# Deep-and-cross ranking network: embedding gather, cross terms, three-layer MLP, sigmoid

A Trainium2 kernel in raw Bass, and a series of changes to it. Each change is traced through the code, then its result is given.

The kernel handles 2048 rows in 16 tiles of 128: GpSimd gathers embedding rows into two `x_buf` buffers, the Tensor engine transposes them and runs three dense layers, and the three cross vectors and the first `D` entries of `out_w` ride along as four extra columns of `w1`. Every matmul operand of the dense layers is split into a rounded float32r part `hi` and a remainder `lo`, and `three_passes` adds hi·hi, hi·lo and lo·hi in PSUM. The weights arrive in 18 loads on the sync queue; the Scalar engine's `split_hi` makes `hi` and the Vector engine's `split_lo` makes `lo`, 15 loads among the groups of the first tile and the three `LATE` loads after it. The eight PSUM banks are `l1_bank` (three), `l2_bank`, `x_bank` (two) and `h_bank` (two). All ordering between engines is by hand-counted semaphores such as `hi_split`, `weights_split`, `xT_ready` and `h1T_ready`.

## The reference

~~~python
import numpy as np
import jax
import jax.numpy as jnp
def _softmax(x, axis=-1):
    return jax.nn.softmax(x, axis=axis)
def _gelu(x):
    return jax.nn.gelu(x, approximate=True)
def _silu(x):
    return jax.nn.silu(x)
def _sigmoid(x):
    return jax.nn.sigmoid(x)
def _layernorm(x, axis=-1, eps=1e-05):
    m = jnp.mean(x, axis=axis, keepdims=True)
    v = jnp.var(x, axis=axis, keepdims=True)
    return (x - m) / jnp.sqrt(v + eps)
def _scatter_add(tgt, idx, src, axis=0):
    return tgt.at[idx].add(src)
def _segment_sum(src, seg, n):
    return jax.ops.segment_sum(src, seg, n)
kernel_name = 'mk_rec_standalone_d1_rec_r8_72999e'
def setup_inputs(seed: int=0):
    np.random.seed(seed)
    _w = jnp.asarray
    def _rec_inputs():
        import jax
        import jax.numpy as jnp
        _rk = jax.random.key(seed)
        r_ids = jnp.stack([jax.random.randint(jax.random.fold_in(jax.random.fold_in(_rk, 1), 0), (2048,), 449, 999945, jnp.int32), jax.random.randint(jax.random.fold_in(jax.random.fold_in(_rk, 1), 1), (2048,), 18, 999839, jnp.int32), jax.random.randint(jax.random.fold_in(jax.random.fold_in(_rk, 1), 2), (2048,), 611, 999903, jnp.int32), jax.random.randint(jax.random.fold_in(jax.random.fold_in(_rk, 1), 3), (2048,), 200, 999716, jnp.int32), jax.random.randint(jax.random.fold_in(jax.random.fold_in(_rk, 1), 4), (2048,), 1, 999701, jnp.int32), jax.random.randint(jax.random.fold_in(jax.random.fold_in(_rk, 1), 5), (2048,), 64, 999919, jnp.int32), jax.random.randint(jax.random.fold_in(jax.random.fold_in(_rk, 1), 6), (2048,), 28, 999409, jnp.int32), jax.random.randint(jax.random.fold_in(jax.random.fold_in(_rk, 1), 7), (2048,), 49, 999881, jnp.int32), jax.random.randint(jax.random.fold_in(jax.random.fold_in(_rk, 1), 8), (2048,), 81, 999921, jnp.int32), jax.random.randint(jax.random.fold_in(jax.random.fold_in(_rk, 1), 9), (2048,), 341, 999959, jnp.int32), jax.random.randint(jax.random.fold_in(jax.random.fold_in(_rk, 1), 10), (2048,), 145, 999885, jnp.int32), jax.random.randint(jax.random.fold_in(jax.random.fold_in(_rk, 1), 11), (2048,), 1564, 999830, jnp.int32), jax.random.randint(jax.random.fold_in(jax.random.fold_in(_rk, 1), 12), (2048,), 427, 999549, jnp.int32), jax.random.randint(jax.random.fold_in(jax.random.fold_in(_rk, 1), 13), (2048,), 331, 999050, jnp.int32), jax.random.randint(jax.random.fold_in(jax.random.fold_in(_rk, 1), 14), (2048,), 3, 999906, jnp.int32), jax.random.randint(jax.random.fold_in(jax.random.fold_in(_rk, 1), 15), (2048,), 62, 999689, jnp.int32), jax.random.randint(jax.random.fold_in(jax.random.fold_in(_rk, 1), 16), (2048,), 30, 999653, jnp.int32), jax.random.randint(jax.random.fold_in(jax.random.fold_in(_rk, 1), 17), (2048,), 574, 999883, jnp.int32), jax.random.randint(jax.random.fold_in(jax.random.fold_in(_rk, 1), 18), (2048,), 275, 999449, jnp.int32), jax.random.randint(jax.random.fold_in(jax.random.fold_in(_rk, 1), 19), (2048,), 6, 999437, jnp.int32), jax.random.randint(jax.random.fold_in(jax.random.fold_in(_rk, 1), 20), (2048,), 171, 999767, jnp.int32), jax.random.randint(jax.random.fold_in(jax.random.fold_in(_rk, 1), 21), (2048,), 782, 999991, jnp.int32), jax.random.randint(jax.random.fold_in(jax.random.fold_in(_rk, 1), 22), (2048,), 11, 999726, jnp.int32), jax.random.randint(jax.random.fold_in(jax.random.fold_in(_rk, 1), 23), (2048,), 276, 999500, jnp.int32), jax.random.randint(jax.random.fold_in(jax.random.fold_in(_rk, 1), 24), (2048,), 29, 999909, jnp.int32), jax.random.randint(jax.random.fold_in(jax.random.fold_in(_rk, 1), 25), (2048,), 42, 124982, jnp.int32)], axis=1)
        return r_ids
    r_ids = _rec_inputs()
    def _L0_rec_setup():
        import jax, jax.numpy as jnp
        import numpy as np
        B, F, E, H = (512, 26, 64, 125000)
        D = F * E
        key = jax.random.key(seed)
        ks = jax.random.split(key, 12)
        s = 0.02
        return {'ids': jax.random.randint(ks[0], (B, F), 0, H), 'emb': jax.random.normal(ks[1], (H, E), jnp.float32) * s, 'cross_w': jax.random.normal(ks[2], (3, D), jnp.float32) * s, 'cross_b': jnp.zeros((3, D), jnp.float32), 'w1': jax.random.normal(ks[3], (D, 1024), jnp.float32) * s, 'b1': jnp.zeros((1024,), jnp.float32), 'w2': jax.random.normal(ks[4], (1024, 512), jnp.float32) * s, 'b2': jnp.zeros((512,), jnp.float32), 'w3': jax.random.normal(ks[5], (512, 256), jnp.float32) * s, 'b3': jnp.zeros((256,), jnp.float32), 'out_w': jax.random.normal(ks[6], (D + 256, 1), jnp.float32) * s, 'out_b': jnp.zeros((), jnp.float32)}
    _L0_rec_all = _L0_rec_setup()
    _L0_rec_in = {k: v for k, v in _L0_rec_all.items() if k in ('emb', 'cross_w', 'cross_b', 'w1', 'b1', 'w2', 'b2', 'w3', 'b3', 'out_w', 'out_b')}
    del _L0_rec_all
    return {'r_ids': r_ids, 'L0_rec_emb': _L0_rec_in['emb'], 'L0_rec_cross_w': _L0_rec_in['cross_w'], 'L0_rec_cross_b': _L0_rec_in['cross_b'], 'L0_rec_w1': _L0_rec_in['w1'], 'L0_rec_b1': _L0_rec_in['b1'], 'L0_rec_w2': _L0_rec_in['w2'], 'L0_rec_b2': _L0_rec_in['b2'], 'L0_rec_w3': _L0_rec_in['w3'], 'L0_rec_b3': _L0_rec_in['b3'], 'L0_rec_out_w': _L0_rec_in['out_w'], 'L0_rec_out_b': _L0_rec_in['out_b']}
def reference(r_ids, L0_rec_emb, L0_rec_cross_w, L0_rec_cross_b, L0_rec_w1, L0_rec_b1, L0_rec_w2, L0_rec_b2, L0_rec_w3, L0_rec_b3, L0_rec_out_w, L0_rec_out_b):
    import jax
    import jax.numpy as jnp
    def _L0_rec_ref(ids, emb, cross_w, cross_b, w1, b1, w2, b2, w3, b3, out_w, out_b):
        import jax, jax.numpy as jnp
        import numpy as np
        B, F, E, H = (512, 26, 64, 125000)
        D = F * E
        x0 = emb[ids].reshape(ids.shape[0], -1)
        x = x0
        for i in range(cross_w.shape[0]):
            s = x @ cross_w[i]
            x = x0 * s[:, None] + cross_b[i] + x
        h = jax.nn.relu(x0 @ w1 + b1)
        h = jax.nn.relu(h @ w2 + b2)
        h = jax.nn.relu(h @ w3 + b3)
        logit = jnp.concatenate([x, h], axis=1) @ out_w + out_b
        return jax.nn.sigmoid(logit)
    y = _L0_rec_ref(r_ids, L0_rec_emb, L0_rec_cross_w, L0_rec_cross_b, L0_rec_w1, L0_rec_b1, L0_rec_w2, L0_rec_b2, L0_rec_w3, L0_rec_b3, L0_rec_out_w, L0_rec_out_b)
    return y
_drawn_inputs = setup_inputs
def setup_inputs(seed=0):
    import zlib
    import numpy as np
    out = dict(_drawn_inputs(seed))
    spreads = {'L0_rec_cross_b': (0.0, 0.8),
     'L0_rec_b1': (0.0, 0.8),
     'L0_rec_b2': (0.0, 0.8),
     'L0_rec_b3': (0.0, 0.494)}
    factors = {'L0_rec_emb': 8.0,
     'L0_rec_cross_w': 8.0,
     'L0_rec_w1': 8.0,
     'L0_rec_w2': 8.0,
     'L0_rec_w3': 8.0}
    for name, (base, spread) in spreads.items():
        noise = np.random.default_rng([zlib.crc32(name.encode()), seed]).standard_normal(out[name].shape)
        drawn = base * np.exp(spread * noise) if base else spread * noise
        out[name] = jnp.asarray(drawn.astype(out[name].dtype))
    for name, factor in factors.items():
        out[name] = (out[name] * factor).astype(out[name].dtype)
    return out
~~~

## The kernel

This version passes the check below.

~~~python
import concourse.bass as bass
from concourse import mybir
from contextlib import ExitStack
def dcn_ranker_kernel(nc, r_ids, emb, cross_w, cross_b, w1, b1, w2, b2, w3, b3, out_w, out_b, out):
    F32 = mybir.dt.float32
    F32R = mybir.dt.float32r
    I32 = mybir.dt.int32
    ALU = mybir.AluOpType
    ACT = mybir.ActivationFunctionType
    P = 128
    B, F = r_ids.shape
    H, E = emb.shape
    D = F * E
    N1, N2, N3 = w1.shape[1], w2.shape[1], w3.shape[1]
    CROSS = cross_w.shape[0]
    TILES = B // P
    K1, K2, K3 = D // P, N1 // P, N2 // P
    VECS = CROSS + 1
    W1C = N1 + VECS
    FPK = P // E
    SIZES = [4, 4, 3, 2]
    NG = len(SIZES)
    GROUPS = [list(range(sum(SIZES[:g]), sum(SIZES[:g + 1]))) for g in range(NG)]
    assert sum(SIZES) == K1
    LAST_SIZES = [4, 4, 2, 1, 1, 1]
    LAST_GROUPS = [list(range(sum(LAST_SIZES[:g]), sum(LAST_SIZES[:g + 1]))) for g in range(len(LAST_SIZES))]
    assert sum(LAST_SIZES) == K1
    def groups(t):
        return LAST_GROUPS if t == TILES - 1 else GROUPS
    FIRST = GROUPS[0][-1] * FPK + FPK
    FINAL = LAST_GROUPS[3][0] * FPK
    assert FIRST % 8 == 0
    def checked(t, f):
        if t == 0:
            return f >= FIRST
        return f % 8 == 1 or t == TILES - 1 and f >= FINAL
    def fields(ks):
        return range(ks[0] * FPK, (ks[-1] + 1) * FPK)
    cut = -(-W1C // 3)
    cut += cut % 2
    PIECES = [(0, cut), (cut, W1C - (W1C - cut) // 2), (W1C - (W1C - cut) // 2, W1C)]
    assert all((b - a) % 2 == 0 and 256 <= b - a <= 512 for a, b in PIECES)
    HB = N1 // P // 2
    assert N1 % P == 0 and N2 == 4 * P and N3 <= 512 and NG % 2 == 0 and HB * P <= 512
    WIDTH = N1
    W2K, W3K = WIDTH // N2, WIDTH // N3
    LOADS = [("w1", k, 1) for k in range(K1)]
    LOADS += [("w2", k, W2K) for k in range(0, K2, W2K)]
    LOADS += [("w3", k, W3K) for k in range(0, K3, W3K)]
    SPLITS = [range(0, 6), range(6, 10), range(10, 13), range(13, 15)]
    LATE = range(15, len(LOADS))
    assert all(GROUPS[g][-1] < SPLITS[g].stop for g in range(NG))
    ctx = ExitStack()
    with ctx:
        def sb(name, shape, dt=F32):
            return ctx.enter_context(nc.sbuf_tensor(name, shape, dt))
        def pb(name):
            return ctx.enter_context(nc.psum_tensor(name, [P, 512], F32))
        def sem(name):
            return ctx.enter_context(nc.semaphore(name))
        with nc.sbuf_tensor("w1_raw", [P, K1, W1C], F32) as w1_raw, nc.sbuf_tensor("w2_raw", [P, K2, N2], F32) as w2_raw, \
                nc.sbuf_tensor("w3_raw", [P, K3, N3], F32) as w3_raw:
            pass
        w1_lo, w2_lo, w3_lo = sb("w1_lo", [P, K1, W1C], F32R), sb("w2_lo", [P, K2, N2], F32R), sb("w3_lo", [P, K3, N3], F32R)
        w1_hi, w2_hi, w3_hi = sb("w1_hi", [P, K1, W1C], F32R), sb("w2_hi", [P, K2, N2], F32R), sb("w3_hi", [P, K3, N3], F32R)
        h1, h2, h3 = sb("h1", [P, N1]), sb("h2", [P, N2]), sb("h3", [P, N3])
        b1_rows, b2_rows, b3_rows = sb("b1_rows", [P, N1]), sb("b2_rows", [P, N2]), sb("b3_rows", [P, N3])
        out_w_rows = sb("out_w_rows", [P, N3])
        out_b_rows = sb("out_b_rows", [P, 1])
        x_buf = [sb(f"x_raw{b}", [P, D]) for b in range(2)]
        xT_hi, xT_lo = sb("xT_hi", [P, K1, P], F32R), sb("xT_lo", [P, K1, P], F32R)
        h1T_hi, h1T_lo = sb("h1T_hi", [P, K2, P], F32R), sb("h1T_lo", [P, K2, P], F32R)
        h2T_hi, h2T_lo = sb("h2T_hi", [P, K3, P], F32R), sb("h2T_lo", [P, K3, P], F32R)
        end_row = sb("end_row", [P, E])
        ids = sb("ids", [P, TILES * F], I32)
        idx = sb("idx", [P, TILES * F], I32)
        assert 2 * TILES * F <= N1
        clamped, wrap = b1_rows[:, 0:TILES * F], b1_rows[:, TILES * F:2 * TILES * F]
        VR = (2 * CROSS + 1) * K1
        vec_rows = sb("vec_rows", [VR, P])
        vec_cols = sb("vec_cols", [P, VR])
        identity = sb("identity", [P, P])
        ones = sb("ones", [P, P])
        bias_sums = sb("bias_sums", [P, CROSS, K1])
        products = sb("products", [P, K1])
        sums, partials = sb("sums", [P, CROSS]), sb("partials", [P, CROSS])
        consts = sb("consts", [P, CROSS])
        dots = sb("dots", [P, TILES, VECS])
        h3_dots = sb("h3_dots", [P, TILES])
        scale = sb("scale", [P, TILES])
        term = sb("term", [P, TILES])
        logits = sb("logits", [P, TILES])
        result = sb("result", [P, TILES])
        table = sb("table", [P, 1])
        l1_bank = [pb(f"l1_bank{i}") for i in range(3)]
        l2_bank = pb("l2_bank")
        x_bank = [pb(f"x_bank{i}") for i in range(2)]
        h_bank = [pb(f"h_bank{i}") for i in range(2)]
        l3_bank = h_bank[1]
        H1_LAST = [h_bank[0], x_bank[0], h_bank[1], x_bank[1]]
        QB = K2 // len(H1_LAST)
        NH = N2 // 2
        L2_LAST, H2_LAST = [l2_bank, l1_bank[0]], [h_bank[0], x_bank[0]]
        def parts(n):
            name, k, m = LOADS[n]
            of = {"w1": (w1_raw, w1_hi, w1_lo), "w2": (w2_raw, w2_hi, w2_lo), "w3": (w3_raw, w3_hi, w3_lo)}[name]
            return [w[:, k:k + m, 0:WIDTH // m] for w in of]
        ids_loaded = sem("ids_loaded")
        end_row_loaded = sem("end_row_loaded")
        buf_filled = [sem(f"buf_filled{b}") for b in range(2)]
        vecs_loaded = sem("vecs_loaded")
        rows_loaded = sem("rows_loaded")
        weights_loaded = [sem(f"weights_loaded{n}") for n in range(len(LOADS))]
        hi_split = sem("hi_split")
        weights_split = sem("weights_split")
        identity_set = sem("identity_set")
        ones_set = sem("ones_set")
        vecs_transposed = sem("vecs_transposed")
        vec_cols_ready = sem("vec_cols_ready")
        cross_hi_ready = sem("cross_hi_ready")
        cross_ready = sem("cross_ready")
        partials_ready = sem("partials_ready")
        consts_summed = sem("consts_summed")
        consts_ready = sem("consts_ready")
        gathered = [[sem(f"gathered{b}_{g}") for g in range(NG)] for b in range(2)]
        gathered_last = [sem(f"gathered_last{g}") for g in range(len(LAST_GROUPS))]
        idx_ready = sem("idx_ready")
        x_transposed = sem("x_transposed")
        xT_hi_ready = sem("xT_hi_ready")
        xT_ready = sem("xT_ready")
        l1_done = sem("l1_done")
        h1_ready = sem("h1_ready")
        dots_ready = sem("dots_ready")
        h1_transposed = sem("h1_transposed")
        h1T_hi_ready = sem("h1T_hi_ready")
        h1T_ready = sem("h1T_ready")
        l2_done = sem("l2_done")
        h2_ready = sem("h2_ready")
        h2_transposed = sem("h2_transposed")
        h2T_hi_ready = sem("h2T_hi_ready")
        h2T_ready = sem("h2T_ready")
        l3_done = sem("l3_done")
        h3_ready = sem("h3_ready")
        h3_read = sem("h3_read")
        chained = sem("chained")
        logits_ready = sem("logits_ready")
        result_ready = sem("result_ready")
        stored = sem("stored")
        block = ctx.enter_context(nc.Block())
        @block.sync
        def _(sync):
            sync.dma_start(ids[:, :], r_ids.rearrange("(p t) f -> p (t f)", p=P)).then_inc(ids_loaded, 16)
            for n, (name, k, m) in enumerate(LOADS):
                src = {"w1": w1, "w2": w2, "w3": w3}[name][k * P:(k + m) * P, :].rearrange("(m p) c -> p m c", m=m)
                sync.dma_start(parts(n)[0], src).then_inc(weights_loaded[n], 16)
                if n == K1 - 1:
                    sync.wait_ge(idx_ready, 2)
                    for rows, vec in ((b1_rows, b1), (b2_rows, b2), (b3_rows, b3), (out_w_rows, out_w[D:D + N3, 0]), (out_b_rows, out_b)):
                        sync.dma_start(rows[:, :], vec.rearrange("(o n) -> o n", o=1).broadcast_to([P, rows.shape[1]])).then_inc(rows_loaded, 16)
            sync.wait_ge(result_ready, 1)
            sync.dma_start(out[:, 0].rearrange("(p t) -> p t", p=P), result[:, :]).then_inc(stored, 16)
            sync.wait_ge(stored, 16)
        @block.gpsimd
        def _(pool):
            pool.memset(identity[:, :], 0.0).then_inc(identity_set, 1)
            pool.wait_ge(identity_set, 1)
            pool.affine_select(out=identity[:, :], in_=identity[:, :], compare_op=ALU.not_equal, fill=1.0,
                               base=0, pattern=[[-1, P]], channel_multiplier=1).then_inc(identity_set, 1)
            pool.memset(ones[:, :], 1.0).then_inc(ones_set, 1)
            last_id = pool.to_reg(H - 1)
            for t in range(TILES):
                for g, ks in enumerate(groups(t)):
                    if t == 0:
                        pool.wait_ge(idx_ready, 1 if g == 0 else 2)
                    if t > 0 or g > 0:
                        pool.wait_ge(buf_filled[t % 2], NG * (t // 2) + g + t % 2)
                    landed = gathered_last[g] if t == TILES - 1 else gathered[t % 2][g]
                    for f in fields(ks):
                        dst = x_buf[t % 2][:, f * E:(f + 1) * E]
                        rows = bass.IndirectOffsetOnAxis(ap=idx[:, t * F + f:t * F + f + 1], axis=0)
                        if checked(t, f):
                            pool.indirect_dma_start(out=dst, out_offset=None, in_=emb, in_offset=rows,
                                                    bounds_check=last_id, oob_is_err=False).then_inc(landed, 16)
                        else:
                            pool.indirect_dma_start(out=dst, out_offset=None, in_=emb, in_offset=rows).then_inc(landed, 16)
        @block.scalar
        def _(act):
            act.dma_start(vec_rows[0:CROSS * K1, :], cross_w.rearrange("v (k p) -> (v k) p", p=P)).then_inc(vecs_loaded, 16)
            act.dma_start(vec_rows[CROSS * K1:VECS * K1, :],
                          out_w[0:D, 0].rearrange("(k p) -> k p", p=P)).then_inc(vecs_loaded, 16)
            act.dma_start(vec_rows[VECS * K1:VR, :], cross_b.rearrange("v (k p) -> (v k) p", p=P)).then_inc(vecs_loaded, 16)
            act.dma_start(end_row[:, :], emb[H - 1:H, :].broadcast_to([P, E])).then_inc(end_row_loaded, 16)
            act.wait_ge(ones_set, 1)
            act.activation(table[:, :], ones[:, 0:1], ACT.Sigmoid)
            def split_hi(n):
                raw, hi, _ = parts(n)
                act.wait_ge(weights_loaded[n], 16)
                act.activation(hi, raw, ACT.Copy).then_inc(hi_split, 1)
            def fill(t, g):
                fs = [f for f in fields(groups(t)[g]) if checked(t, f)]
                step = fs[1] - fs[0] if len(fs) > 1 else 1
                assert fs == list(range(fs[0], fs[-1] + 1, step))
                act.activation(x_buf[t % 2][:, :].rearrange("p (f e) -> p f e", e=E)[:, fs[0]:fs[-1] + 1:step, :],
                               end_row[:, :].rearrange("p (o e) -> p o e", o=1).broadcast_to([P, len(fs), E]),
                               ACT.Copy).then_inc(buf_filled[t % 2], 1)
            def x_hi(t, g):
                act.wait_ge(x_transposed, NG * t + g + 1)
                ks = groups(t)[g]
                act.activation(xT_hi[:, ks[0]:ks[-1] + 1, :].rearrange("p k b -> p (k b)"),
                               x_bank[g % 2][:, 0:len(ks) * P], ACT.Copy).then_inc(xT_hi_ready, 1)
                if t + 2 < TILES:
                    for i, later in enumerate(groups(t + 2)):
                        if (ks[0] if g else 0) <= later[-1] <= ks[-1]:
                            fill(t + 2, i)
            def h1_hi(t):
                for half in range(2):
                    act.wait_ge(h1_transposed, 2 * t + half + 1)
                    act.activation(h1T_hi[:, half * HB:(half + 1) * HB, :].rearrange("p k b -> p (k b)"),
                                   h_bank[half][:, 0:HB * P], ACT.Relu).then_inc(h1T_hi_ready, 1)
            def h2_hi(t):
                act.wait_ge(h2_transposed, t + 1)
                act.activation(h2T_hi[:, :, :].rearrange("p k b -> p (k b)"), h_bank[0][:, 0:K3 * P],
                               ACT.Relu).then_inc(h2T_hi_ready, 1)
            def h2_hi_last(t):
                for half, bank in enumerate(H2_LAST):
                    act.wait_ge(h2_transposed, t + half + 1)
                    act.activation(h2T_hi[:, half * K3 // 2:(half + 1) * K3 // 2, :].rearrange("p k b -> p (k b)"),
                                   bank[:, 0:NH], ACT.Relu).then_inc(h2T_hi_ready, 1)
            def h1_hi_last(t):
                for q, bank in enumerate(H1_LAST):
                    act.wait_ge(h1_transposed, 2 * t + q + 1)
                    act.activation(h1T_hi[:, q * QB:(q + 1) * QB, :].rearrange("p k b -> p (k b)"),
                                   bank[:, 0:QB * P], ACT.Relu).then_inc(h1T_hi_ready, 1)
            def first_step():
                for g in range(NG):
                    for n in SPLITS[g]:
                        split_hi(n)
                        if n == 0:
                            cross_hi()
                        if n == 1:
                            fills()
                    x_hi(0, g)
                h1_hi(0)
                for n in LATE:
                    split_hi(n)
            def step(t):
                x_hi(t, 0)
                h2_hi(t - 1)
                x_hi(t, 1)
                x_hi(t, 2)
                x_hi(t, 3)
                h1_hi(t)
            def last_step(t):
                x_hi(t, 0)
                h2_hi(t - 1)
                x_hi(t, 1)
                for g in range(2, len(LAST_GROUPS)):
                    x_hi(t, g)
                h1_hi_last(t)
                h2_hi_last(t)
            def cross_hi():
                act.wait_ge(vecs_transposed, 1)
                act.activation(vec_cols[:, :], h_bank[0][:, 0:VR], ACT.Copy).then_inc(vec_cols_ready, 1)
                act.wait_ge(vec_cols_ready, 1)
                act.activation(w1_hi[:, :, N1:W1C], vec_cols[:, 0:VECS * K1].rearrange("p (v k) -> p k v", v=VECS),
                               ACT.Copy).then_inc(cross_hi_ready, 1)
            def fills():
                act.wait_ge(end_row_loaded, 16)
                for t in range(2):
                    for g in range(NG):
                        if t > 0 or g > 0:
                            fill(t, g)
            first_step()
            for t in range(1, TILES - 1):
                step(t)
            last_step(TILES - 1)
            act.wait_ge(logits_ready, 1)
            act.activation(result[:, :], logits[:, :], ACT.Sigmoid).then_inc(result_ready, 1)
        @block.vector
        def _(dve):
            links = [0]
            def link(instruction):
                links[0] += 1
                instruction.then_inc(chained, 1)
                dve.wait_ge(chained, links[0])
            def split_lo(n):
                raw, hi, lo = parts(n)
                dve.wait_ge(hi_split, n + 1)
                dve.tensor_tensor(lo, raw, hi.bitcast(F32), ALU.subtract).then_inc(weights_split, 1)
            def x_lo(t, g):
                dve.wait_ge(xT_hi_ready, NG * t + g + 1)
                ks = groups(t)[g]
                dve.tensor_tensor(xT_lo[:, ks[0]:ks[-1] + 1, :].rearrange("p k b -> p (k b)"), x_bank[g % 2][:, 0:len(ks) * P],
                                  xT_hi[:, ks[0]:ks[-1] + 1, :].rearrange("p k b -> p (k b)").bitcast(F32),
                                  ALU.subtract).then_inc(xT_ready, 1)
            def relu_lo(bank, cols, hi, lo, done):
                dve.scalar_tensor_tensor(out=lo, in0=bank[:, 0:cols], scalar=0.0, in1=hi.bitcast(F32),
                                         op0=ALU.max, op1=ALU.subtract).then_inc(done, 1)
            def l1_out(t):
                for i, ((a, b), bank) in enumerate(zip(PIECES, l1_bank)):
                    e = min(b, N1)
                    dve.wait_ge(l1_done, len(PIECES) * t + i + 1)
                    dve.tensor_tensor(h1[:, a:e], bank[:, 0:e - a], b1_rows[:, a:e], ALU.add).then_inc(h1_ready, 1)
            def dots_out(t):
                a = PIECES[-1][0]
                dve.tensor_copy(dots[:, t, :],
                                l1_bank[-1][:, N1 - a:W1C - a]).then_inc(dots_ready, 1)
            def l2_out(t):
                dve.wait_ge(l2_done, t + 1)
                dve.tensor_tensor(h2[:, :], l2_bank[:, 0:N2], b2_rows[:, :], ALU.add).then_inc(h2_ready, 1)
            def l2_out_last(t):
                for half, bank in enumerate(L2_LAST):
                    dve.wait_ge(l2_done, t + half + 1)
                    part = slice(half * NH, (half + 1) * NH)
                    dve.tensor_tensor(h2[:, part], bank[:, 0:NH], b2_rows[:, part], ALU.add).then_inc(h2_ready, 1)
            def h2_lo_last(t):
                for half, bank in enumerate(H2_LAST):
                    dve.wait_ge(h2T_hi_ready, t + half + 1)
                    part = slice(half * K3 // 2, (half + 1) * K3 // 2)
                    relu_lo(bank, NH, h2T_hi[:, part, :].rearrange("p k b -> p (k b)"),
                            h2T_lo[:, part, :].rearrange("p k b -> p (k b)"), h2T_ready)
            def l3_out(t):
                dve.wait_ge(l3_done, t + 1)
                dve.tensor_tensor(h3[:, :], l3_bank[:, 0:N3], b3_rows[:, :], ALU.add).then_inc(h3_ready, 1)
                dve.wait_ge(h3_ready, t + 1)
                dve.scalar_tensor_tensor(out=h3[:, :], in0=h3[:, :], scalar=0.0, in1=out_w_rows[:, :], op0=ALU.max,
                                         op1=ALU.mult, accum_out=h3_dots[:, t:t + 1]).then_inc(h3_read, 1)
            def h1_lo(t):
                for half in range(2):
                    dve.wait_ge(h1T_hi_ready, 2 * t + half + 1)
                    part = slice(half * HB, (half + 1) * HB)
                    relu_lo(h_bank[half], HB * P, h1T_hi[:, part, :].rearrange("p k b -> p (k b)"),
                            h1T_lo[:, part, :].rearrange("p k b -> p (k b)"), h1T_ready)
            def h1_lo_last(t):
                for q, bank in enumerate(H1_LAST):
                    dve.wait_ge(h1T_hi_ready, 2 * t + q + 1)
                    part = slice(q * QB, (q + 1) * QB)
                    relu_lo(bank, QB * P, h1T_hi[:, part, :].rearrange("p k b -> p (k b)"),
                            h1T_lo[:, part, :].rearrange("p k b -> p (k b)"), h1T_ready)
            def h2_lo(t):
                dve.wait_ge(h2T_hi_ready, t + 1)
                relu_lo(h_bank[0], K3 * P, h2T_hi[:, :, :].rearrange("p k b -> p (k b)"),
                        h2T_lo[:, :, :].rearrange("p k b -> p (k b)"), h2T_ready)
            def cross_consts():
                b = vec_cols[:, VECS * K1:VR].rearrange("p (v k) -> p v k", v=CROSS)
                link(dve.tensor_copy(bias_sums[:, 0, :], b[:, 0, :]))
                for i in range(1, CROSS):
                    link(dve.tensor_tensor(bias_sums[:, i, :], bias_sums[:, i - 1, :], b[:, i, :], ALU.add))
                for i in range(CROSS):
                    link(dve.tensor_tensor_reduce(out=products[:, :], in0=bias_sums[:, i, :],
                                                  in1=vec_cols[:, (i + 1) * K1:(i + 2) * K1], scale=1.0, scalar=0.0,
                                                  op0=ALU.mult, op1=ALU.add, accum_out=sums[:, i:i + 1]))
                dve.tensor_copy(partials[:, :], sums[:, :]).then_inc(partials_ready, 1)
            def cross_logits():
                dve.wait_ge(consts_ready, 1)
                dve.wait_ge(dots_ready, TILES)
                link(dve.tensor_scalar(scale[:, :], dots[:, :, 0], 1.0, None, ALU.add))
                for i in range(1, CROSS):
                    link(dve.tensor_tensor(term[:, :], scale[:, :], dots[:, :, i], ALU.mult))
                    link(dve.scalar_tensor_tensor(out=scale[:, :], in0=term[:, :], scalar=consts[:, i - 1:i],
                                                  in1=scale[:, :], op0=ALU.add, op1=ALU.add))
                link(dve.tensor_tensor(scale[:, :], scale[:, :], dots[:, :, CROSS], ALU.mult))
                link(dve.tensor_scalar(term[:, :], scale[:, :], consts[:, CROSS - 1:CROSS], out_b_rows[:, 0:1], ALU.add, ALU.add))
            def first_step():
                for g in range(NG):
                    for n in SPLITS[g]:
                        split_lo(n)
                    if g == 0:
                        cross_consts()
                    x_lo(0, g)
                dve.wait_ge(consts_summed, 1)
                dve.tensor_copy(consts[:, :], h_bank[1][:, 0:CROSS]).then_inc(consts_ready, 1)
                dve.wait_ge(rows_loaded, 5 * 16)
                l1_out(0)
                dots_out(0)
                h1_lo(0)
                for n in LATE:
                    split_lo(n)
            def begin(t):
                x_lo(t, 0)
                l2_out(t - 1)
                h2_lo(t - 1)
                l3_out(t - 1)
                x_lo(t, 1)
                x_lo(t, 2)
            def step(t):
                begin(t)
                x_lo(t, 3)
                l1_out(t)
                dots_out(t)
                h1_lo(t)
            def last_step(t):
                begin(t)
                for g in range(3, len(LAST_GROUPS)):
                    x_lo(t, g)
                l1_out(t)
                h1_lo_last(t)
                dots_out(t)
                cross_logits()
                l2_out_last(t)
                h2_lo_last(t)
                l3_out(t)
            def to_indices(a, b):
                c, w = clamped[:, a:b], wrap[:, a:b]
                link(dve.tensor_scalar(c, ids[:, a:b], float(-H), float(H - 1), ALU.max, ALU.min))
                if b > FIRST:
                    last = (TILES - 1) * F + FINAL - a
                    link(dve.tensor_scalar(c[:, 0:F - a], ids[:, a:F], float(-H), float(H), ALU.max, ALU.min))
                    every, given = (x.rearrange("p (t f) -> p t f", f=F)[:, :, 1::8] for x in (clamped, ids[:, :]))
                    link(dve.tensor_scalar(every, given, float(-H), float(H), ALU.max, ALU.min))
                    link(dve.tensor_scalar(c[:, last:], ids[:, a + last:b], float(-H), float(H), ALU.max, ALU.min))
                link(dve.tensor_scalar(w, c, 0.0, float(H), ALU.is_lt, ALU.mult))
                link(dve.tensor_tensor(idx[:, a:b], c, w, ALU.add))
                dve.sem_inc(idx_ready, 1)
            dve.wait_ge(ids_loaded, 16)
            to_indices(0, FIRST)
            to_indices(FIRST, TILES * F)
            dve.wait_ge(cross_hi_ready, 1)
            dve.tensor_tensor(w1_lo[:, :, N1:W1C], vec_cols[:, 0:VECS * K1].rearrange("p (v k) -> p k v", v=VECS),
                              w1_hi[:, :, N1:W1C].bitcast(F32), ALU.subtract).then_inc(cross_ready, 1)
            first_step()
            for t in range(1, TILES - 1):
                step(t)
            last_step(TILES - 1)
            dve.wait_ge(h3_read, TILES)
            dve.tensor_tensor(logits[:, :], term[:, :], h3_dots[:, :], ALU.add).then_inc(logits_ready, 1)
        @block.tensor
        def _(pe):
            def three_passes(bank_of, hi, lo, w_hi, w_lo, k, last_k):
                for n, (x, w) in enumerate(((hi, w_hi), (hi, w_lo), (lo, w_hi))):
                    for bank, a, b in bank_of:
                        done = pe.matmul(bank[:, 0:b - a], x[:, k, :], w[:, k, a:b],
                                         start=(k == 0 and n == 0), stop=(k == last_k and n == 2))
                return done
            def transpose_x(t, g):
                if NG * t + g >= 2:
                    pe.wait_ge(xT_ready, NG * t + g - 1)
                ks = groups(t)[g]
                if t == TILES - 1:
                    pe.wait_ge(gathered_last[g], 16 * len(ks) * FPK)
                else:
                    pe.wait_ge(gathered[t % 2][g], 16 * len(ks) * FPK * (t // 2 + 1))
                for i, k in enumerate(ks):
                    done = pe.transpose(x_bank[g % 2][:, i * P:(i + 1) * P], x_buf[t % 2][:, k * P:(k + 1) * P], identity[:, :])
                done.then_inc(x_transposed, 1)
            def l1(t, g, part=slice(None), first=False):
                ks = groups(t)[g][part]
                if ks[0] == 0 and t > 0:
                    pe.wait_ge(dots_ready, t)
                pe.wait_ge(xT_ready, NG * t + g + 1)
                for k in ks:
                    if first:
                        pe.wait_ge(weights_split, k + 1)
                    if k < K1 - 1:
                        three_passes([(l1_bank[i], a, b) for i, (a, b) in enumerate(PIECES)],
                                     xT_hi, xT_lo, w1_hi, w1_lo, k, K1 - 1)
                    else:
                        for i, (a, b) in enumerate(PIECES):
                            three_passes([(l1_bank[i], a, b)], xT_hi, xT_lo, w1_hi, w1_lo, k, K1 - 1).then_inc(l1_done, 1)
            def h1_chunks(t, bank, ks):
                for i, k in enumerate(ks):
                    piece = next(n for n, (a, b) in enumerate(PIECES) if (k + 1) * P <= b)
                    pe.wait_ge(h1_ready, len(PIECES) * t + piece + 1)
                    done = pe.transpose(bank[:, i * P:(i + 1) * P], h1[:, k * P:(k + 1) * P], identity[:, :])
                done.then_inc(h1_transposed, 1)
            def transpose_h1(t):
                for half in range(2):
                    if half == 1 and t > 0:
                        pe.wait_ge(h3_ready, t)
                    h1_chunks(t, h_bank[half], range(half * HB, (half + 1) * HB))
            def transpose_h1_last(t):
                pe.wait_ge(h3_ready, t)
                for q, bank in enumerate(H1_LAST):
                    h1_chunks(t, bank, range(q * QB, (q + 1) * QB))
            def l2(t, ks):
                pe.wait_ge(h1T_ready, 2 * t + 1 + ks[-1] // HB)
                if t == 0:
                    last = LOADS.index(("w2", ks[-1] // W2K * W2K, W2K))
                    pe.wait_ge(weights_split, last + 1)
                for k in ks:
                    done = three_passes([(l2_bank, 0, N2)], h1T_hi, h1T_lo, w2_hi, w2_lo, k, K2 - 1)
                if ks[-1] == K2 - 1:
                    done.then_inc(l2_done, 1)
            def l2_last(t):
                for q in range(len(H1_LAST)):
                    pe.wait_ge(h1T_ready, 2 * t + 1 + q)
                    ks = range(q * QB, (q + 1) * QB)
                    order = [(k, half) for k in ks for half in range(2)] if ks[-1] < K2 - 1 else \
                        [(k, half) for half in range(2) for k in ks]
                    for k, half in order:
                        for n, (x, w) in enumerate(((h1T_hi, w2_hi), (h1T_hi, w2_lo), (h1T_lo, w2_hi))):
                            done = pe.matmul(L2_LAST[half][:, 0:NH], x[:, k, :], w[:, k, half * NH:(half + 1) * NH],
                                             start=(k == 0 and n == 0), stop=(k == K2 - 1 and n == 2))
                        if k == K2 - 1:
                            done.then_inc(l2_done, 1)
            def transpose_h2(t):
                pe.wait_ge(h2_ready, t + 1)
                for i in range(K3):
                    done = pe.transpose(h_bank[0][:, i * P:(i + 1) * P], h2[:, i * P:(i + 1) * P], identity[:, :])
                done.then_inc(h2_transposed, 1)
            def transpose_h2_last(t):
                for half, bank in enumerate(H2_LAST):
                    pe.wait_ge(h2_ready, t + half + 1)
                    for i in range(K3 // 2):
                        k = half * K3 // 2 + i
                        done = pe.transpose(bank[:, i * P:(i + 1) * P], h2[:, k * P:(k + 1) * P], identity[:, :])
                    done.then_inc(h2_transposed, 1)
            def l3(t, halves=1):
                if t == 0:
                    pe.wait_ge(weights_split, len(LOADS))
                for half in range(halves):
                    pe.wait_ge(h2T_ready, t + half + 1)
                    for k in range(half * K3 // halves, (half + 1) * K3 // halves):
                        done = three_passes([(l3_bank, 0, N3)], h2T_hi, h2T_lo, w3_hi, w3_lo, k, K3 - 1)
                done.then_inc(l3_done, 1)
            BODY, LAST = slice(0, -1), slice(-1, None)
            def first_step():
                transpose_x(0, 0)
                for g in range(NG):
                    l1(0, g, BODY, first=True)
                    if g < NG - 1:
                        transpose_x(0, g + 1)
                    l1(0, g, LAST, first=True)
                pe.wait_ge(ones_set, 1)
                pe.wait_ge(partials_ready, 1)
                pe.matmul(h_bank[1][:, 0:CROSS], ones[:, :], partials[:, :], start=True, stop=True).then_inc(consts_summed, 1)
                pe.wait_ge(consts_ready, 1)
                transpose_h1(0)
                l2(0, range(0, HB))
            def begin(t):
                transpose_x(t, 0)
                l2(t - 1, range(HB, K2))
                l1(t, 0, slice(0, 1))
                transpose_h2(t - 1)
                l1(t, 0, slice(1, -1))
                l3(t - 1)
                transpose_x(t, 1)
                l1(t, 0, LAST)
                l1(t, 1, BODY)
                transpose_x(t, 2)
                l1(t, 1, LAST)
            def step(t):
                begin(t)
                l1(t, 2, BODY)
                transpose_x(t, 3)
                l1(t, 2, LAST)
                l1(t, 3)
                transpose_h1(t)
                l2(t, range(0, HB))
            def last_step(t):
                begin(t)
                for g in range(3, len(LAST_GROUPS)):
                    transpose_x(t, g)
                    l1(t, g - 1)
                l1(t, len(LAST_GROUPS) - 1)
                transpose_h1_last(t)
                l2_last(t)
                transpose_h2_last(t)
                l3(t, halves=2)
            pe.wait_ge(identity_set, 2)
            pe.wait_ge(vecs_loaded, 3 * 16)
            pe.transpose(h_bank[0][:, 0:VR], vec_rows[:, :], identity[0:VR, 0:VR]).then_inc(vecs_transposed, 1)
            pe.wait_ge(cross_ready, 1)
            first_step()
            for t in range(1, TILES - 1):
                step(t)
            last_step(TILES - 1)
_INS = ["r_ids", "L0_rec_emb", "L0_rec_cross_w", "L0_rec_cross_b", "L0_rec_w1", "L0_rec_b1", "L0_rec_w2", "L0_rec_b2",
        "L0_rec_w3", "L0_rec_b3", "L0_rec_out_w", "L0_rec_out_b"]
def kernel(**inputs):
    import numpy as _np
    import concourse.bacc as _bacc
    from concourse import mybir as _mybir
    from concourse.bass_utils import run_bass_kernel_spmd as _run
    nc = _bacc.Bacc("TRN2", target_bir_lowering=False, num_devices=1)
    arrays, args = {}, []
    for name in _INS:
        a = _np.ascontiguousarray(inputs[name])
        if a.ndim == 0:
            a = a.reshape(1)
        arrays[f"in_{name}"] = a
        args.append(nc.dram_tensor(f"in_{name}", a.shape, _mybir.dt.from_np(a.dtype), kind="ExternalInput").ap())
    rows = inputs["r_ids"].shape[0]
    args.append(nc.dram_tensor("out_0", (rows, 1), _mybir.dt.float32, kind="ExternalOutput").ap())
    dcn_ranker_kernel(nc, *args)
    r = _run(nc, [arrays], core_ids=[0])
    return r.results[0]["out_0"]
~~~

## The check

Each version is built for the chip and then run in the instruction-level simulator with its race detector on. The run must end, and the outputs must be finite and agree with the reference within bounds. A version can fail by a data race (a PSUM bank conflict among them), a semaphore race, a deadlock, NaN or inf, wrong values, a read of memory that it has not written, or a refusal by the build. The simulator fills memory that was never written with NaN and refuses most reads of bytes that still belong to an earlier tile.

## Change 1, to the kernel above

~~~diff
--- before.py
+++ after.py
@@ -101,16 +101,26 @@
         QB = K2 // len(H1_LAST)
         NH = N2 // 2
         L2_LAST, H2_LAST = [l2_bank, l1_bank[0]], [h_bank[0], x_bank[0]]
+        HI_BANK = [l2_bank, h_bank[1], h_bank[0]]
+        HALF = WIDTH // 2
         def parts(n):
             name, k, m = LOADS[n]
             of = {"w1": (w1_raw, w1_hi, w1_lo), "w2": (w2_raw, w2_hi, w2_lo), "w3": (w3_raw, w3_hi, w3_lo)}[name]
             return [w[:, k:k + m, 0:WIDTH // m] for w in of]
+        def half_of(part, i):
+            m = part.shape[1]
+            return part[:, :, i * HALF:(i + 1) * HALF] if m == 1 else part[:, i * m // 2:(i + 1) * m // 2, :]
+        def like(bank, part):
+            return bank[:, 0:HALF].rearrange("p (m c) -> p m c", m=part.shape[1])
+        def splits_done(n):
+            return 2 * min(n + 1, LATE[0]) + max(0, n + 1 - LATE[0])
         ids_loaded = sem("ids_loaded")
         end_row_loaded = sem("end_row_loaded")
         buf_filled = [sem(f"buf_filled{b}") for b in range(2)]
         vecs_loaded = sem("vecs_loaded")
         rows_loaded = sem("rows_loaded")
         weights_loaded = [sem(f"weights_loaded{n}") for n in range(len(LOADS))]
+        hi_staged = sem("hi_staged")
         hi_split = sem("hi_split")
         weights_split = sem("weights_split")
         identity_set = sem("identity_set")
@@ -196,6 +206,15 @@
                 raw, hi, _ = parts(n)
                 act.wait_ge(weights_loaded[n], 16)
                 act.activation(hi, raw, ACT.Copy).then_inc(hi_split, 1)
+                if n in LATE:
+                    return
+                act.wait_ge(hi_split, n + 1)
+                for i in range(2):
+                    place = 2 * n + i
+                    if place >= len(HI_BANK):
+                        act.wait_ge(weights_split, place - len(HI_BANK) + 1)
+                    half = half_of(hi, i)
+                    act.activation(like(HI_BANK[place % len(HI_BANK)], half), half.bitcast(F32), ACT.Copy).then_inc(hi_staged, 1)
             def fill(t, g):
                 fs = [f for f in fields(groups(t)[g]) if checked(t, f)]
                 step = fs[1] - fs[0] if len(fs) > 1 else 1
@@ -285,8 +304,16 @@
                 dve.wait_ge(chained, links[0])
             def split_lo(n):
                 raw, hi, lo = parts(n)
-                dve.wait_ge(hi_split, n + 1)
-                dve.tensor_tensor(lo, raw, hi.bitcast(F32), ALU.subtract).then_inc(weights_split, 1)
+                if n in LATE:
+                    dve.wait_ge(hi_split, n + 1)
+                    dve.tensor_tensor(lo, raw, hi.bitcast(F32), ALU.subtract).then_inc(weights_split, 1)
+                    return
+                for i in range(2):
+                    place = 2 * n + i
+                    dve.wait_ge(hi_staged, place + 1)
+                    half = half_of(raw, i)
+                    dve.tensor_tensor(half_of(lo, i), half, like(HI_BANK[place % len(HI_BANK)], half),
+                                      ALU.subtract).then_inc(weights_split, 1)
             def x_lo(t, g):
                 dve.wait_ge(xT_hi_ready, NG * t + g + 1)
                 ks = groups(t)[g]
@@ -450,7 +477,8 @@
                 pe.wait_ge(xT_ready, NG * t + g + 1)
                 for k in ks:
                     if first:
-                        pe.wait_ge(weights_split, k + 1)
+                        pe.wait_ge(weights_split, splits_done(k))
+                        pe.wait_ge(hi_split, k + 1)
                     if k < K1 - 1:
                         three_passes([(l1_bank[i], a, b) for i, (a, b) in enumerate(PIECES)],
                                      xT_hi, xT_lo, w1_hi, w1_lo, k, K1 - 1)
@@ -476,7 +504,8 @@
                 pe.wait_ge(h1T_ready, 2 * t + 1 + ks[-1] // HB)
                 if t == 0:
                     last = LOADS.index(("w2", ks[-1] // W2K * W2K, W2K))
-                    pe.wait_ge(weights_split, last + 1)
+                    pe.wait_ge(weights_split, splits_done(last))
+                    pe.wait_ge(hi_split, last + 1)
                 for k in ks:
                     done = three_passes([(l2_bank, 0, N2)], h1T_hi, h1T_lo, w2_hi, w2_lo, k, K2 - 1)
                 if ks[-1] == K2 - 1:
@@ -523,6 +552,7 @@
                     l1(0, g, LAST, first=True)
                 pe.wait_ge(ones_set, 1)
                 pe.wait_ge(partials_ready, 1)
+                pe.wait_ge(weights_split, splits_done(LATE[0] - 1))
                 pe.matmul(h_bank[1][:, 0:CROSS], ones[:, :], partials[:, :], start=True, stop=True).then_inc(consts_summed, 1)
                 pe.wait_ge(consts_ready, 1)
                 transpose_h1(0)
~~~

The change makes `split_hi` copy each non-`LATE` load's `hi` in halves into the PSUM banks of `HI_BANK`, where `split_lo` reads them, and recounts most waits on `weights_split`. Two things are to be checked: whether `l3(0)`, still waiting for `len(LOADS)`, reads `w3_lo` only after its split, and whether each `HI_BANK` bank is free of its other readers and writers whenever it is filled.

`l3(0)` waits for 18 on `weights_split`, while the 15 early loads now add 2 each and the three `LATE` loads 1 each: 33, with `w3_lo` last. The 18 is met early, but `l3(0)` also waits for `h2T_ready` 1, added by `h2_lo(0)` in the Vector engine's `begin(1)`. The Trainium skill's page "PSUM — Partial Sum Buffer" calls that queue strict FIFO. `split_lo(17)` stands before `begin(1)` and itself waited for `hi_split` 18, so both parts of `w3` are written.

Place p uses bank p % 3. From place 3 on, the Scalar engine waits for p - 2 on `weights_split`, so place p - 3 has been read. `h_bank[0]` is first filled at place 2, in `split_hi(1)`; `cross_hi` comes before it and waits for `vecs_transposed` and `vec_cols_ready`, so transpose and copy are over. `cross_hi_ready` is also given before place 3 waits, so `split_lo(0)` can run.

At the end, the matmul into `h_bank[1]` waits for 30, every staged half read; `transpose_h1(0)` and `l2` follow it on the Tensor engine.

Verdict: it passes the check.

Result: the version passed the check.

## Change 2, on top of change 1

~~~diff
--- before.py
+++ after.py
@@ -536,7 +536,8 @@
                     done.then_inc(h2_transposed, 1)
             def l3(t, halves=1):
                 if t == 0:
-                    pe.wait_ge(weights_split, len(LOADS))
+                    pe.wait_ge(weights_split, splits_done(len(LOADS) - 1))
+                    pe.wait_ge(hi_split, len(LOADS))
                 for half in range(halves):
                     pe.wait_ge(h2T_ready, t + half + 1)
                     for k in range(half * K3 // halves, (half + 1) * K3 // halves):
~~~

The change makes `l3` at `t == 0` wait for `splits_done(len(LOADS) - 1)` on `weights_split` and for `len(LOADS)` on `hi_split`. Two things are to be checked: whether `weights_split` reaches exactly the count that `splits_done` gives for the last load, and whether the Scalar and Vector engines can finish every `LATE` split without needing anything that follows these waits on the Tensor engine.

`splits_done(17)` is 2 * min(18, 15) + max(0, 18 - 15), that is 30 + 3 = 33. `split_lo` adds one per half for loads 0 to 14, 30 increments, and one for each of loads 15, 16 and 17. The Vector engine calls it once per load, so the semaphore ends at exactly 33. `split_hi` adds one to `hi_split` for every load, `LATE` or not, so that one ends at 18.

Before the `LATE` loop the Scalar engine last waits in `h1_hi(0)` for `h1_transposed` 2, and the Vector engine in `h1_lo(0)` for `h1T_hi_ready` 2. The first comes from `transpose_h1(0)`, which the Tensor engine issues in `first_step`, ahead of `begin(1)` where `l3(0)` stands, and the second from `h1_hi(0)`. Inside the loop the Scalar engine needs only `weights_loaded[15]` to `[17]`, from the sync queue, and the Vector engine only `hi_split` 16 to 18.

`transpose_h2(0)`, issued before `l3(0)`, already waits for `h2_ready` 1, which `l2_out(0)` gives after the Vector engine's `LATE` loop. Both waits therefore find their counts reached, and no circle forms.

Verdict: it passes the check.

Result: the version passed the check.

## Change 3, on top of change 2

~~~diff
--- before.py
+++ after.py
@@ -105,8 +105,8 @@
         HALF = WIDTH // 2
         def parts(n):
             name, k, m = LOADS[n]
-            of = {"w1": (w1_raw, w1_hi, w1_lo), "w2": (w2_raw, w2_hi, w2_lo), "w3": (w3_raw, w3_hi, w3_lo)}[name]
-            return [w[:, k:k + m, 0:WIDTH // m] for w in of]
+            hi, lo = {"w1": (w1_hi, w1_lo), "w2": (w2_hi, w2_lo), "w3": (w3_hi, w3_lo)}[name]
+            return hi[:, k:k + m, 0:WIDTH // m], lo[:, k:k + m, 0:WIDTH // m]
         def half_of(part, i):
             m = part.shape[1]
             return part[:, :, i * HALF:(i + 1) * HALF] if m == 1 else part[:, i * m // 2:(i + 1) * m // 2, :]
~~~

The change makes `parts` return two views, `hi` and `lo`, instead of the three views `raw`, `hi` and `lo`. Two things are to be checked: whether every caller, `split_hi` and `split_lo` included, unpacks as many values as `parts` returns, and whether `parts(n)[0]` in the load loop names the buffer, with the dtype, into which the weights must land.

`split_hi` has `raw, hi, _ = parts(n)` and `split_lo` has `raw, hi, lo = parts(n)`, while `parts` now returns two views. Each would fail to unpack at its first call, in the `first_step` of the Scalar and the Vector engine. Those blocks are printed after `@block.sync`, so the load loop is traced ahead of both.

In that loop `parts(n)[0]` used to be the `raw` view, declared `F32`. Now index 0 is `hi`, and `w1_hi` is declared `F32R`. At n = 0 the statement `sync.dma_start(parts(n)[0], src)` takes `src` from `w1`, a float32 DRAM tensor, and writes float32r.

The dtypes differ, so this DMA casts. The Trainium skill's page "DMA: Bandwidth & Descriptors" says that a float32r destination always casts and that only a DMA issued from GpSimd can cast. The sync queue cannot, so the first weight load is refused while the kernel is being built, before any unpacking is tried.

Verdict: the build refuses it.

Result: the version was refused by the build.

~~~text
ValueError: only gpsimd can initiate dmas that cast (dtypes that differ, or float32r to float32r), but attempted to cast in_=AP(tensor=DRamTensorHandle(name='in_L0_rec_w1', shape=VecI64([1664, 1024]), dtype=dt.float32, base_partition=0, manual_sbuf_range=None, manual_base_name=None, donated_from=None), offset=0, ap=[[1024, 128], [131072, 1], [1, 1024]], const_val=None, runtime_checks=(), dep_tracking_offset=None) to out=AP(tensor=SBTensorHandle(name='w1_hi', shape=VecI64([128, 13, 1028]), dtype=dt.float32r, base_partition=0, manual_sbuf_range=None, manual_base_name=None, donated_from=None), offset=0, ap=[[13364, 128], [1028, 1], [1, 1024]], const_val=None, runtime_checks=(), dep_tracking_offset=None)
  line 616, in kernel: dcn_ranker_kernel(nc, *args)
  line 160, in dcn_ranker_kernel: @block.sync
[cut]
~~~

## Change 4, on top of change 2

~~~diff
--- before.py
+++ after.py
@@ -477,8 +477,7 @@
                 pe.wait_ge(xT_ready, NG * t + g + 1)
                 for k in ks:
                     if first:
-                        pe.wait_ge(weights_split, splits_done(k))
-                        pe.wait_ge(hi_split, k + 1)
+                        pe.wait_ge(weights_split, k + 1)
                     if k < K1 - 1:
                         three_passes([(l1_bank[i], a, b) for i, (a, b) in enumerate(PIECES)],
                                      xT_hi, xT_lo, w1_hi, w1_lo, k, K1 - 1)
~~~

The change replaces the two waits of `l1` under `first`, on `splits_done(k)` and on `hi_split`, by one wait for `k + 1` on `weights_split`. Two things are to be checked: whether both halves of `w1_lo` for block `k` are written before `three_passes` reads them, given the earlier wait on `xT_ready`, and whether `w1_hi` for block `k` is likewise written by then.

`l1(0, g)` first waits for `xT_ready` g + 1, which the Vector engine's `x_lo(0, g)` adds. In that engine's `first_step`, `x_lo(0, g)` comes after `split_lo` of every load in `SPLITS[0]` to `SPLITS[g]`, and its queue is FIFO. Those stops are 6, 10, 13 and 15; the last blocks of the groups are 3, 7, 10 and 12, each below its stop. By then `weights_split` stands at 12, 20, 26 and 30, so both halves of `w1_lo` for block `k` are written. The new wait asks for at most 4, 8, 11 and 13, which is already met, so it neither orders nor blocks anything.

For `w1_hi`, each half of `split_lo(k)` waits for `hi_staged` 2k + 1 or 2k + 2. The Scalar engine adds these only after `act.wait_ge(hi_split, n + 1)`, that is after the activation that writes `hi` has completed. The chain `hi_split`, `hi_staged`, `split_lo`, `x_lo`, `xT_ready` thus puts the write before the matmul.

The cross columns 1024 to 1027 are covered by `pe.wait_ge(cross_ready, 1)` ahead of `first_step`.

Verdict: it passes the check.

Result: the version passed the check.

## Change 5, on top of change 2

~~~diff
--- before.py
+++ after.py
@@ -553,7 +553,6 @@
                     l1(0, g, LAST, first=True)
                 pe.wait_ge(ones_set, 1)
                 pe.wait_ge(partials_ready, 1)
-                pe.wait_ge(weights_split, splits_done(LATE[0] - 1))
                 pe.matmul(h_bank[1][:, 0:CROSS], ones[:, :], partials[:, :], start=True, stop=True).then_inc(consts_summed, 1)
                 pe.wait_ge(consts_ready, 1)
                 transpose_h1(0)
~~~

The change removes the Tensor engine's wait on `weights_split` for `splits_done(LATE[0] - 1)` ahead of the matmul of `ones` and `partials`. Two things are to be checked: whether the last `split_lo` read of `h_bank[1]` is over before that matmul writes the bank, and whether `h_bank[0]` and `l2_bank` are free of staged halves before `transpose_h1(0)` and `l2` write them.

`h_bank[1]` takes places 1, 4, ..., 28, the last in load 14. The Tensor engine issues the matmul of `ones` and `partials` after `l1(0, 3, ...)`, whose `pe.wait_ge(xT_ready, NG * t + g + 1)` asks for 4. The fourth increment belongs to `x_lo(0, 3)`, which stands on the Vector engine behind `split_lo(13)` and `split_lo(14)`. That queue is FIFO, and an increment fires on completion, so all 30 subtractions, place 28 included, have read their banks. Each waited for `hi_staged`, so the Scalar engine's fills are behind them too.

`l2_bank` is last filled at place 27 and `h_bank[0]` at place 29. Both are read by the same 30 subtractions, so `xT_ready` 4 covers them as well. `transpose_h1(0)` comes later on the Tensor engine, and `l2(0, range(0, HB))` still has its own wait for `splits_done(14)` = 30.

After the matmul, `consts` is copied from `h_bank[1]` behind `consts_summed`, and `transpose_h1(0)` starts only after `pe.wait_ge(consts_ready, 1)`. Every access to the three banks stays ordered.

Verdict: it passes the check.

Result: the version passed the check.
